# A change to a kernel

A Trainium2 kernel in Tile for eight cores. Each change is traced through the code before it is run; then its result is given, and at the end why.

## The inputs

From the reference program:

~~~python
kernel_name = 'mk_xattn_seq_d1_seqx_r4_8824ba'
~~~

The reference program's inputs, by name, type and shape, before any split over the cores:

~~~text
x: bfloat16 [8, 512, 320]
ctx_2048: bfloat16 [8, 64, 512]
fside_S_0: bfloat16 [512]
L0_xattn_W_q: bfloat16 [320, 320]
L0_xattn_W_k: bfloat16 [512, 320]
L0_xattn_W_v: bfloat16 [512, 320]
L0_xattn_W_k_ip: bfloat16 [512, 320]
L0_xattn_W_v_ip: bfloat16 [512, 320]
L0_xattn_W_out: bfloat16 [320, 320]
L0_xattn_b_out: bfloat16 [320]
~~~

## The kernel

This version passes the check below.

~~~python
import numpy as np
import ml_dtypes
from concourse import mybir
from concourse.libnrt import PhysicalAddress, logical_to_physical_core_id
from concourse.kernels.custom_comms.operand import get_peer_info
ET = mybir.EngineType
AF = mybir.ActivationFunctionType
ALU = mybir.AluOpType
AX = mybir.AxisListType
BF = mybir.dt.bfloat16
F32 = mybir.dt.float32
H, DH, T, NIP = 20, 16, 60, 4
NPAIR = H // 2
C = 320
E = 512
NJ = 4
def input_shard_spec():
    return {
        "x": (("core_a", "core_b", "hbm"), None, None),
        "ctx_2048": (("core_a", "core_b", "hbm"), None, None),
    }
def _consts():
    p = np.arange(128)
    ident = np.eye(128)
    mask8 = (p[:, None] // 16 == np.arange(8)[None, :]).astype(np.float32)
    maskA = ((p[:, None] // 16) % 2 == np.arange(2)[None, :]).astype(np.float32)
    maskV = ((p[:, None] // 64 == np.arange(2)[None, :]) & (p[:, None] % 64 < T)).astype(np.float32)
    maskG = ((p[:, None] // 64 == p[None, :] // 64) & (p[:, None] % 64 < T) & (p[None, :] % 64 < T)).astype(np.float32)
    sel = np.zeros((4, 32, 3, 2, 64), np.float32)
    for g in range(4):
        for c in range(3 if g < 2 else 2):
            for i in range(2):
                sel[g, g * 6 + c * 2 + i, c, i, :T] = 1.0
    a = np.concatenate([ident, mask8, maskA, maskV], 1).astype(ml_dtypes.bfloat16)
    b = np.concatenate([maskG, sel.reshape(128, 384)], 1).astype(ml_dtypes.bfloat16)
    return a, b
def kernel(tc, ins, outs):
    nc = tc.nc
    out = outs[0]
    x, ctx, fs = ins["x"], ins["ctx_2048"], ins["fside_S_0"]
    Wq, Wk, Wv = ins["L0_xattn_W_q"], ins["L0_xattn_W_k"], ins["L0_xattn_W_v"]
    Wki, Wvi, Wo, bo = (ins["L0_xattn_W_k_ip"], ins["L0_xattn_W_v_ip"], ins["L0_xattn_W_out"], ins["L0_xattn_b_out"])
    ca, cs = _consts()
    ca_d = nc.inline_tensor(ca, name="ca_const")
    cs_d = nc.inline_tensor(cs, name="cs_const")
    with (
        tc.sbuf_pool(name="cst", bufs=1) as cp,
        tc.sbuf_pool(name="wk", bufs=4) as wp,
        tc.psum_pool(name="ps", bufs=3) as pp,
        tc.psum_pool(name="pq", bufs=2) as pq,
        tc.psum_pool(name="pu", bufs=2) as pu,
    ):
        def ct(shape, name, dt=BF):
            return cp.tile(shape, dt, name=name)
        def bank(dt=F32, name="bank", t="s"):
            pool = {"a": pp, "s": pq, "u": pu}[t]
            return pool.tile([128, 512 if dt == F32 else 1024], dt, name=name, tag=t)
        xs = [ct([128, 2, 384], f"xs{h}") for h in range(2)]
        cx = ct([64, E], "cx")
        wq = ct([128, 3, 384], "wq")
        wk = ct([128, 4, 384], "wk_")
        wv = ct([128, 4, C], "wv")
        wki = ct([128, 4, 384], "wki")
        wvi = ct([128, 4, 384], "wvi")
        wo = ct([128, 3, C], "wo")
        wf = ct([128, C], "wf")
        cst = ct([128, 140], "cst")
        cst2 = ct([128, 512], "cst2")
        fmb = ct([128, NJ], "fmb")
        fm = ct([128, NJ], "fm", F32)
        ident = cst[:, 0:128]
        mask8 = cst[:, 128:136]
        maskA = cst[:, 136:138]
        maskV = cst[:, 138:140]
        maskG = cst2[:, 0:128]
        sel = cst2[:, 128:512].rearrange("p (c m) -> p c m", c=3)
        with tc.manual_schedule(engines={ET.PE, ET.DVE, ET.Activation, ET.Pool, ET.SP}):
            xv = x[0].rearrange("(p j) c -> p j c", j=NJ)
            nc.sync.dma_start(out=cst[:], in_=ca_d[:, :])
            nc.scalar.dma_start(out=wk[:, :, 0:C], in_=Wk.rearrange("(k p) c -> p k c", p=128))
            nc.sync.dma_start(out=cx[:], in_=ctx[0])
            nc.sync.dma_start(out=xs[0][:, :, 0:C], in_=xv[:, 0:2, :])
            nc.sync.dma_start(out=wq[:, 0:2, 0:C], in_=Wq[0:256, :].rearrange("(k p) c -> p k c", p=128))
            nc.sync.dma_start(out=wq[0:64, 2, 0:C], in_=Wq[256:320, :])
            nc.scalar.dma_start(out=cst2[:], in_=cs_d[:, :])
            nc.sync.dma_start(out=wv[:], in_=Wv.rearrange("(k p) c -> p k c", p=128))
            nc.sync.dma_start(out=xs[1][:, :, 0:C], in_=xv[:, 2:4, :])
            nc.sync.dma_start(out=wki[:, :, 0:C], in_=Wki.rearrange("(k p) c -> p k c", p=128))
            nc.sync.dma_start(out=wvi[:, :, 0:C], in_=Wvi.rearrange("(k p) c -> p k c", p=128))
            nc.sync.dma_start(out=fmb[:], in_=fs.rearrange("(p j) -> p j", j=NJ))
            nc.sync.dma_start(out=wo[:, 0:2, :], in_=Wo[0:256, :].rearrange("(k p) c -> p k c", p=128))
            nc.sync.dma_start(out=wo[0:64, 2, :], in_=Wo[256:320, :])
            nc.scalar.preload_act_table_set("natural_log_exp_and_others")
            warm = ct([128, 512], "warm")
            nc.vector.memset(warm[:], 0.0)
            wb = bank(name="wb")
            for _ in range(8):
                nc.tensor.matmul(wb[:], lhsT=warm[:, 0:128], rhs=warm[:], start=True, stop=True)
            for h in range(2):
                nc.vector.memset(xs[h][:, :, C:384], 0.0)
            nc.vector.memset(wq[:, :, C:384], 0.0)
            nc.vector.memset(wq[64:128, 2, :], 0.0)
            nc.vector.memset(wk[:, :, C:384], 0.0)
            m = ct([128, NJ, 32], "m")
            nc.vector.memset(m[:], 0.0)
            oxt = [ct([128, 384], f"oxt{j}") for j in range(NJ)]
            oxi = [ct([128, 128], f"oxi{j}") for j in range(NJ)]
            nc.gpsimd.memset(wki[:, :, C:384], 0.0)
            nc.gpsimd.memset(wvi[:, :, C:384], 0.0)
            nc.gpsimd.memset(wo[64:128, 2, :], 0.0)
            nc.gpsimd.memset(wf[:], 0.0)
            nc.gpsimd.dma_start(out=wf[80:81, :], in_=bo[None, :])
            ones = ct([128, 128], "ones")
            nc.gpsimd.memset(ones[:], 1.0)
            for j in range(NJ):
                nc.vector.memset(oxt[j][:, C:384], 0.0)
                nc.vector.memset(oxi[j][:, 80:128], 0.0)
                nc.vector.memset(oxi[j][:, 80:81], 1.0)
            kb = ct([128, 3, 2, 64], "kb")
            ctp = bank(BF, "ctp", "u")
            for k in range(4):
                nc.tensor.transpose(ctp[:, k * 64:(k + 1) * 64], cx[:, k * 128:(k + 1) * 128], ident[0:64, 0:64])
            cT = ct([128, 4, 2, 64], "cT")
            ctv = ctp[:, 0:256].rearrange("p (k t) -> p k t", k=4)
            nc.vector.tensor_copy(cT[:, :, 0, :], ctv)
            nc.scalar.copy(cT[:, :, 1, :], ctv)
            xT = [ct([128, 3, 128], f"xT{j}") for j in range(NJ)]
            qT = [ct([128, 3, 128], f"qT{j}") for j in range(NJ)]
            def x_transpose(j, eng):
                tp = bank(BF, "xtp", "u")
                for c in range(3):
                    nc.tensor.transpose(tp[:, c * 128:(c + 1) * 128], xs[j // 2][:, j % 2, c * 128:(c + 1) * 128], ident)
                dst = xT[j][:].rearrange("p c s -> p (c s)")
                if eng == "v":
                    nc.vector.tensor_copy(dst, tp[:, 0:384])
                else:
                    nc.scalar.copy(dst, tp[:, 0:384])
            def q_proj(j):
                qp = bank(name="qp", t="u")
                for c in range(3):
                    for k in range(3):
                        nc.tensor.matmul(qp[:, c * 128:(c + 1) * 128], lhsT=wq[:, k, c * 128:(c + 1) * 128], rhs=xT[j][:, k, :], start=(k == 0), stop=(k == 2))
                nc.scalar.copy(qT[j][:].rearrange("p c s -> p (c s)"), qp[:, 0:384])
            def scores_max(j, pair):
                g0 = 2 * pair
                sx = [bank(name="sx", t="a") for _ in range(2)]
                for c in range(3 if g0 == 0 else 2):
                    for g in (g0, g0 + 1):
                        nc.tensor.matmul(sx[g - g0][:, c * 128:(c + 1) * 128], lhsT=qT[j][32 * g:32 * g + 32, c, :],
                                         rhs=kb[32 * g:32 * g + 32, c], start=True, stop=True, tile_position=(32 * g, 0))
                nh = 6 if g0 == 0 else 4
                for g in (g0, g0 + 1):
                    nc.vector.tensor_reduce(
                        out=m[:, j, g * 6:g * 6 + nh],
                        in_=sx[g - g0][:, 0:nh * 64].rearrange("p (h t) -> p h t", t=64)[:, :, 0:T],
                        axis=AX.X, op=ALU.max, negate=True)
            nb = pu.tile([128, 512], F32, name="nb", tag="nb", bufs=1)
            def n2(j):
                return nb[:, j * H:(j + 1) * H]
            def ipS(j):
                return nb[:, 80 + j * 80:160 + j * 80]
            PT, UU = {}, {}
            MT = {}
            def max_t(j):
                mtp = bank(BF, "mtp")
                for g in range(4):
                    nc.tensor.transpose(mtp[32 * g:32 * g + 32, 0:128], m[:, j, :], ident)
                mT = wp.tile([128, 128], BF, name="mT")
                nc.scalar.copy(mT[:], mtp[:, 0:128])
                MT[j] = mT
                PT[j] = []
            def expo(j, pair):
                g0 = 2 * pair
                mT = MT[j]
                sts = [bank(name="st") for _ in range(2)]
                nc_ = 3 if g0 == 0 else 2
                for c in range(nc_):
                    for s_ in range(2):
                        for g in (g0, g0 + 1):
                            rows = slice(32 * g, 32 * g + 32)
                            dst = sts[g - g0][:, c * 128:(c + 1) * 128]
                            if s_ == 0:
                                nc.tensor.matmul(dst, lhsT=sel[rows, c, :], rhs=mT[rows, :], start=True, stop=False, tile_position=(32 * g, 0))
                            else:
                                nc.tensor.matmul(dst, lhsT=kb[rows, c], rhs=qT[j][rows, c, :], start=False, stop=True, tile_position=(32 * g, 0))
                for g in (g0, g0 + 1):
                    n = nc_ * 128
                    pt = wp.tile([128, 384], BF, name=f"pt{g}")
                    nc.scalar.activation(pt[:, 0:n], sts[g - g0][:, 0:n], AF.Exp, scale=0.25)
                    PT[j].append(pt)
            def values(j, offload):
                u = pu.tile([128, 512], F32, name="u", tag="u", bufs=2)
                UU[j] = u
                for g in range(4):
                    n = 384 if g < 2 else 256
                    pt = PT[j][g]
                    yp = bank(name="yp", t="a")
                    nc.tensor.matmul(yp[:, 0:n], lhsT=g2[:], rhs=pt[:, 0:n], start=True, stop=True)
                    py = wp.tile([128, 384], BF, name=f"py{g}", bufs=3)
                    if offload and g == 3:
                        ys = wp.tile([128, 256], BF, name="ys", bufs=2)
                        nc.scalar.copy(ys[:], yp[:, 0:n])
                        nc.gpsimd.tensor_tensor(out=py[:, 0:n], in0=ys[:], in1=pt[:, 0:n], op=ALU.mult)
                    else:
                        nc.vector.tensor_tensor(out=py[:, 0:n], in0=yp[:, 0:n], in1=pt[:, 0:n], op=ALU.mult)
                    for c in range(3 if g < 2 else 2):
                        pr = 4 * c + g
                        nc.tensor.matmul(u[:, pr * 42:(pr + 1) * 42], lhsT=pt[:, c * 128:(c + 1) * 128], rhs=vb[:, pr], start=True, stop=True)
                    PT[j][g] = (pt, py)
            def norms(j):
                for g in range(4):
                    for c in range(3 if g < 2 else 2):
                        pr = 4 * c + g
                        nc.tensor.matmul(nb[:, j * H + 2 * pr:j * H + 2 * pr + 2], lhsT=PT[j][g][1][:, c * 128:(c + 1) * 128], rhs=maskV, start=True, stop=True)
            def ip_scores(j):
                for c in range(3):
                    nn = 32 if c < 2 else 16
                    nc.tensor.matmul(nb[:, 80 + j * 80 + 32 * c:80 + j * 80 + 32 * c + nn], lhsT=qT[j][:, c, :],
                                     rhs=kip[:, c].rearrange("p h n -> p (h n)")[:, 0:nn], start=True, stop=True)
            kip = ct([128, 3, 8, 4], "kip")
            vip = ct([128, 3, 8, 4], "vip")
            def ip_proj(w, dst, nm):
                ip = bank(name="ip", t="u")
                for c in range(3):
                    for k in range(4):
                        nc.tensor.matmul(ip[:, c * 4:(c + 1) * 4], lhsT=w[:, k, c * 128:(c + 1) * 128], rhs=cT[:, k, 0, T:64], start=(k == 0), stop=(k == 3))
                sm = ct([128, 12], nm)
                nc.scalar.copy(sm[:], ip[:, 0:12])
                nc.gpsimd.tensor_tensor(
                    out=dst[:],
                    in0=sm[:].rearrange("p (c n) -> p c n", c=3).unsqueeze(2).to_broadcast([128, 3, 8, 4]),
                    in1=mask8.unsqueeze(1).unsqueeze(3).to_broadcast([128, 3, 8, 4]),
                    op=ALU.mult)
            os_ = [ct([128, C], f"o{j}") for j in range(NJ)]
            W, F, EE = {}, {}, {}
            def fin_a(j):
                uv = UU[j][:, 0:420].rearrange("p (h e) -> p h e", e=21)
                w0 = wp.tile([128, H], F32, name="w0")
                nc.scalar.activation(w0[:], uv[:, :, 16], AF.Square, scale=1e-12)
                nc.vector.tensor_tensor(out=w0[:], in0=n2(j), in1=w0[:], op=ALU.max)
                w1 = wp.tile([128, H], F32, name="w1")
                nc.scalar.activation(w1[:], w0[:], AF.Ln)
                nc.scalar.activation(w1[:], w1[:], AF.Exp, scale=-0.5)
                W[j] = w1
            def text_out(j, offload):
                uv = UU[j][:, 0:420].rearrange("p (h e) -> p h e", e=21)
                rec = wp.tile([128, H], F32, name="rec")
                nc.vector.reciprocal(rec[:], uv[:, :, 16])
                dst = oxt[j][:, 0:C].rearrange("p (h d) -> p h d", d=DH)
                rb = rec[:].unsqueeze(2).to_broadcast([128, H, DH])
                if offload:
                    us = wp.tile([128, H, DH], F32, name="us", bufs=2)
                    nc.scalar.copy(us[:], uv[:, :, 0:DH])
                    nc.gpsimd.tensor_tensor(out=dst, in0=us[:], in1=rb, op=ALU.mult)
                else:
                    nc.vector.tensor_tensor(out=dst, in0=uv[:, :, 0:DH], in1=rb, op=ALU.mult)
            def fin_b(j):
                uv = UU[j][:, 0:420].rearrange("p (h e) -> p h e", e=21)
                f = wp.tile([128, H, NIP], F32, name="f")
                fv = f[:].rearrange("p h n -> p (h n)")
                nc.vector.tensor_tensor(out=f[:], in0=uv[:, :, 17:21], in1=W[j][:].unsqueeze(2).to_broadcast([128, H, NIP]), op=ALU.mult)
                nc.vector.scalar_tensor_tensor(out=fv, in0=ipS(j), scalar=0.25, in1=fv, op0=ALU.mult, op1=ALU.add)
                mx = wp.tile([128, H], F32, name="mx")
                nc.vector.tensor_reduce(out=mx[:], in_=f[:], axis=AX.X, op=ALU.max)
                nc.vector.tensor_tensor(out=f[:], in0=f[:], in1=mx[:].unsqueeze(2).to_broadcast([128, H, NIP]), op=ALU.subtract)
                e = wp.tile([128, H, NIP], F32, name="e")
                nc.scalar.activation(e[:], f[:], AF.Exp)
                EE[j] = e
            def fin_c(j):
                e = EE[j]
                se = wp.tile([128, H], F32, name="se")
                nc.vector.tensor_reduce(out=se[:], in_=e[:], axis=AX.X, op=ALU.add)
                nc.vector.reciprocal(se[:], se[:])
                nc.vector.scalar_tensor_tensor(
                    out=oxi[j][:, 0:80].rearrange("p (h n) -> p h n", n=NIP), in0=e[:],
                    scalar=fm[:, j:j + 1],
                    in1=se[:].unsqueeze(2).to_broadcast([128, H, NIP]), op0=ALU.mult, op1=ALU.mult)
            OT = {}
            def out_a(j):
                otp = bank(BF, "otp")
                for k in range(3):
                    nc.tensor.transpose(otp[:, k * 128:(k + 1) * 128], oxt[j][:, k * 128:(k + 1) * 128], ident)
                oT = wp.tile([128, 4, 128], BF, name="oT")
                nc.scalar.copy(oT[:, 0:3].rearrange("p k s -> p (k s)"), otp[:, 0:384])
                fp = bank(name="fp", t="a")
                for k in range(3):
                    nc.tensor.matmul(fp[:, 0:C], lhsT=oT[:, k, :], rhs=wo[:, k, :], start=(k == 0), stop=False)
                OT[j] = (oT, fp)
            def out_b(j):
                oT, fp = OT[j]
                otp = bank(BF, "otp2")
                nc.tensor.transpose(otp[:, 0:128], oxi[j][:], ident)
                nc.scalar.copy(oT[:, 3], otp[:, 0:128])
                for c in range(3):
                    w_ = 128 if c < 2 else 64
                    nc.tensor.matmul(fp[:, c * 128:c * 128 + w_], lhsT=xT[j][:, c, :], rhs=ident[:, 0:w_], start=False, stop=False)
                nc.tensor.matmul(fp[:, 0:C], lhsT=oT[:, 3, :], rhs=wf[:], start=False, stop=True)
                nc.scalar.copy(os_[j][:], fp[:, 0:C])
            x_transpose(0, "v")
            kp = bank(name="kp", t="u")
            for c in range(3):
                for k in range(4):
                    nc.tensor.matmul(kp[:, c * 64:(c + 1) * 64], lhsT=wk[:, k, c * 128:(c + 1) * 128], rhs=cT[:, k, 0, :], start=(k == 0), stop=(k == 3))
            nc.vector.tensor_tensor(
                out=kb[:],
                in0=kp[:, 0:192].rearrange("p (c t) -> p c t", c=3).unsqueeze(2).to_broadcast([128, 3, 2, 64]),
                in1=maskA.unsqueeze(1).unsqueeze(3).to_broadcast([128, 3, 2, 64]),
                op=ALU.mult)
            nc.vector.memset(kb[:, :, :, T:64], 0.0)
            q_proj(0)
            x_transpose(1, "v")
            x_transpose(2, "v")
            x_transpose(3, "v")
            scores_max(0, 0)
            q_proj(1)
            scores_max(0, 1)
            q_proj(2)
            scores_max(1, 0)
            max_t(0)
            q_proj(3)
            scores_max(1, 1)
            expo(0, 0)
            gp = bank(name="gp", t="u")
            for k in range(4):
                nc.tensor.matmul(gp[:, 0:128], lhsT=cT[:, k], rhs=cT[:, k], start=(k == 0), stop=(k == 3))
            gs = ct([128, 128], "gs", F32)
            nc.scalar.copy(gs[:], gp[:, 0:128])
            sqc = ct([128, 4, 4], "sqc")
            nc.gpsimd.tensor_tensor(out=sqc[:], in0=cT[:, :, 0, T:64], in1=cT[:, :, 0, T:64], op=ALU.mult)
            g2 = ct([128, 128], "g2")
            nc.gpsimd.tensor_tensor(out=g2[:], in0=gs[:], in1=maskG, op=ALU.mult)
            np_ = bank(name="np_", t="u")
            for k in range(4):
                nc.tensor.matmul(np_[:, 0:4], lhsT=ones[:], rhs=sqc[:, k, :], start=(k == 0), stop=(k == 3))
            rn = ct([128, 4], "rn", F32)
            rn2 = ct([128, 4], "rn2", F32)
            nc.vector.tensor_scalar(rn[:], np_[:, 0:4], 1e-24, 4.0, ALU.max, ALU.mult)
            expo(0, 1)
            nc.scalar.activation(rn[:], rn[:], AF.Ln)
            nc.scalar.activation(rn2[:], rn[:], AF.Exp, scale=-0.5)
            vp = bank(name="vp", t="u")
            for k in range(4):
                nc.tensor.matmul(vp[:, 0:C], lhsT=cT[:, k], rhs=wv[:, k, :], start=(k == 0), stop=(k == 3))
            vs = ct([128, C], "vs")
            nc.scalar.copy(vs[:], vp[:, 0:C])
            vb = ct([128, NPAIR, 2, 21], "vb")
            nc.gpsimd.tensor_tensor(
                out=vb[:, :, :, 0:DH],
                in0=vs[:].rearrange("p (a i d) -> p a i d", a=NPAIR, i=2),
                in1=maskV.unsqueeze(1).unsqueeze(3).to_broadcast([128, NPAIR, 2, DH]),
                op=ALU.mult)
            nc.gpsimd.tensor_copy(vb[:, :, :, 16], maskV.unsqueeze(1).to_broadcast([128, NPAIR, 2]))
            tn = ct([128, 2, 4], "tn", F32)
            rt = ct([128, 4], "rt", F32)
            nc.gpsimd.tensor_tensor(out=rt[:], in0=gs[:, T:64], in1=rn2[:], op=ALU.mult)
            nc.gpsimd.tensor_tensor(
                out=tn[:], in0=rt[:].unsqueeze(1).to_broadcast([128, 2, 4]),
                in1=maskV.unsqueeze(2).to_broadcast([128, 2, 4]), op=ALU.mult)
            nc.gpsimd.tensor_copy(vb[:, :, :, 17:21], tn[:].unsqueeze(1).to_broadcast([128, NPAIR, 2, 4]))
            nc.gpsimd.tensor_copy(fm[:], fmb[:])
            max_t(1)
            scores_max(2, 0)
            expo(1, 0)
            scores_max(2, 1)
            ip_proj(wki, kip, "kips")
            expo(1, 1)
            max_t(2)
            scores_max(3, 0)
            expo(2, 0)
            scores_max(3, 1)
            ip_proj(wvi, vip, "vips")
            expo(2, 1)
            for j in range(NJ):
                ip_scores(j)
            values(0, True)
            max_t(3)
            expo(3, 0)
            wp_ = bank(name="wp_")
            for c in range(3):
                nr = 32 if c < 2 else 16
                nc.tensor.matmul(wp_[32 * c:32 * c + nr, 0:C], lhsT=vip[:, c].rearrange("p h n -> p (h n)")[:, 0:nr], rhs=wo[:, c, :], start=True, stop=True)
            nc.scalar.copy(wf[0:80, :], wp_[0:80, 0:C])
            expo(3, 1)
            values(1, True)
            norms(0)
            fin_a(0)
            text_out(0, True)
            fin_b(0)
            fin_c(0)
            values(2, True)
            norms(1)
            out_a(0)
            out_b(0)
            fin_a(1)
            text_out(1, True)
            fin_b(1)
            fin_c(1)
            values(3, False)
            norms(2)
            out_a(1)
            out_b(1)
            fin_a(2)
            text_out(2, False)
            norms(3)
            fin_a(3)
            fin_b(2)
            text_out(3, False)
            fin_c(2)
            fin_b(3)
            out_a(2)
            out_b(2)
            out_a(3)
            fin_c(3)
            out_b(3)
        rv = [ct([128, 8, C], f"rv{j}") for j in range(NJ)]
        oall = out.rearrange("b (p j) c -> p b j c", j=NJ)
        with tc.collective(replica_groups=[list(range(8))], shared_outs=[r[:] for r in rv], sems=NJ) as cc:
            for arm in tc.SwitchCoreId([ET.Pool, ET.SP], n=128):
                r = arm.logical % 8
                dst = arm.logical - r
                core = lambda q: PhysicalAddress.from_phys(logical_to_physical_core_id(dst + q))
                info = get_peer_info(arm.pa, core(0))
                if r != 0:
                    for j in range(NJ):
                        cc.remote_dma(rv[j][:, r, :], os_[j][:], remote_sem=cc.sems[j],
                                      pid=info.peer_pid, routing_id=info.peer_routing_id,
                                      dma_engine_mask=info.peer_dma_mask)
                else:
                    cc.wait_entry_barrier(synchronizes=[r_[:] for r_ in rv])
                    tot = sum(get_peer_info(core(q), core(0)).peer_dma_mask.bit_count() for q in range(1, 8))
                    for j in range(NJ):
                        nc.sync.dma_start(out=oall[:, 0, j, :], in_=os_[j][:])
                        cc.wait_inc(cc.sems[j], tot, acquire=[rv[j][:]])
                        nc.sync.dma_start(out=oall[:, 1:8, j, :], in_=rv[j][:, 1:8, :])
~~~

## The check

Each version is built for the chip and then run in the instruction-level simulator with its race detector on. The run must end, and the outputs must be finite and agree with the reference within bounds. A version can fail by a data race, a semaphore race, a deadlock, NaN or inf, wrong values, a read of memory that it has not written, or a refusal by the build. The simulator fills memory that was never written with NaN and refuses most reads of bytes that still belong to an earlier tile. Tile gives a tile its slot at its first write; tiles of one tag take their slots in the order in which the code first writes them, while other ready work may be reordered; a deadlock over slots is found when the kernel is built. The race detector takes semaphore waits and drains, with what follows from them, as order. Queue order serves between TensorE's matmuls and transposes, except in the row-tile case below; on another engine it does not order a compute instruction's write after an earlier compute instruction's read, whatever the distance. It also counts as data races, when nothing orders them, two engines on one PSUM bank and 32-partition quadrant, reads included; two matmuls from different row tiles of one tiling mode into one bank and quadrant; and two Pool instructions in which different Q7 cores both read or both write the same 16 partitions, the cores being counted from each operand's start partition. A wait on an engine's compute instruction covers its earlier compute instructions. Most reads of SBUF or PSUM bytes last written under another tensor's name are refused, padding included.

## Change 1, to the kernel above

~~~diff
--- before.py
+++ after.py
@@ -47,8 +47,8 @@
         tc.sbuf_pool(name="cst", bufs=1) as cp,
         tc.sbuf_pool(name="wk", bufs=4) as wp,
         tc.psum_pool(name="ps", bufs=3) as pp,
-        tc.psum_pool(name="pq", bufs=2) as pq,
-        tc.psum_pool(name="pu", bufs=2) as pu,
+        tc.psum_pool(name="pq", bufs=3) as pq,
+        tc.psum_pool(name="pu", bufs=1) as pu,
     ):
         def ct(shape, name, dt=BF):
             return cp.tile(shape, dt, name=name)
@@ -83,8 +83,8 @@
             nc.sync.dma_start(out=wq[:, 0:2, 0:C], in_=Wq[0:256, :].rearrange("(k p) c -> p k c", p=128))
             nc.sync.dma_start(out=wq[0:64, 2, 0:C], in_=Wq[256:320, :])
             nc.scalar.dma_start(out=cst2[:], in_=cs_d[:, :])
+            nc.sync.dma_start(out=xs[1][:, :, 0:C], in_=xv[:, 2:4, :])
             nc.sync.dma_start(out=wv[:], in_=Wv.rearrange("(k p) c -> p k c", p=128))
-            nc.sync.dma_start(out=xs[1][:, :, 0:C], in_=xv[:, 2:4, :])
             nc.sync.dma_start(out=wki[:, :, 0:C], in_=Wki.rearrange("(k p) c -> p k c", p=128))
             nc.sync.dma_start(out=wvi[:, :, 0:C], in_=Wvi.rearrange("(k p) c -> p k c", p=128))
             nc.sync.dma_start(out=fmb[:], in_=fs.rearrange("(p j) -> p j", j=NJ))
@@ -117,7 +117,8 @@
                 nc.vector.memset(oxi[j][:, 80:128], 0.0)
                 nc.vector.memset(oxi[j][:, 80:81], 1.0)
             kb = ct([128, 3, 2, 64], "kb")
-            ctp = bank(BF, "ctp", "u")
+            misc = bank(name="misc", t="u")
+            ctp = misc[:, 352:480].bitcast(BF)
             for k in range(4):
                 nc.tensor.transpose(ctp[:, k * 64:(k + 1) * 64], cx[:, k * 128:(k + 1) * 128], ident[0:64, 0:64])
             cT = ct([128, 4, 2, 64], "cT")
@@ -126,17 +127,16 @@
             nc.scalar.copy(cT[:, :, 1, :], ctv)
             xT = [ct([128, 3, 128], f"xT{j}") for j in range(NJ)]
             qT = [ct([128, 3, 128], f"qT{j}") for j in range(NJ)]
-            def x_transpose(j, eng):
-                tp = bank(BF, "xtp", "u")
-                for c in range(3):
-                    nc.tensor.transpose(tp[:, c * 128:(c + 1) * 128], xs[j // 2][:, j % 2, c * 128:(c + 1) * 128], ident)
-                dst = xT[j][:].rearrange("p c s -> p (c s)")
-                if eng == "v":
-                    nc.vector.tensor_copy(dst, tp[:, 0:384])
-                else:
-                    nc.scalar.copy(dst, tp[:, 0:384])
+            def x_transpose(h):
+                tp = bank(BF, "xtp")
+                for jj in range(2):
+                    for c in range(3):
+                        nc.tensor.transpose(tp[:, jj * 384 + c * 128:jj * 384 + (c + 1) * 128], xs[h][:, jj, c * 128:(c + 1) * 128], ident)
+                return tp
+            def x_evac(tp, j):
+                nc.vector.tensor_copy(xT[j][:].rearrange("p c s -> p (c s)"), tp[:, (j % 2) * 384:(j % 2 + 1) * 384])
             def q_proj(j):
-                qp = bank(name="qp", t="u")
+                qp = bank(name="qp")
                 for c in range(3):
                     for k in range(3):
                         nc.tensor.matmul(qp[:, c * 128:(c + 1) * 128], lhsT=wq[:, k, c * 128:(c + 1) * 128], rhs=xT[j][:, k, :], start=(k == 0), stop=(k == 2))
@@ -154,7 +154,7 @@
                         out=m[:, j, g * 6:g * 6 + nh],
                         in_=sx[g - g0][:, 0:nh * 64].rearrange("p (h t) -> p h t", t=64)[:, :, 0:T],
                         axis=AX.X, op=ALU.max, negate=True)
-            nb = pu.tile([128, 512], F32, name="nb", tag="nb", bufs=1)
+            nb = pu.tile([128, 512], F32, name="nb", tag="nb")
             def n2(j):
                 return nb[:, j * H:(j + 1) * H]
             def ipS(j):
@@ -162,7 +162,7 @@
             PT, UU = {}, {}
             MT = {}
             def max_t(j):
-                mtp = bank(BF, "mtp")
+                mtp = nb[:, 400:464].bitcast(BF)
                 for g in range(4):
                     nc.tensor.transpose(mtp[32 * g:32 * g + 32, 0:128], m[:, j, :], ident)
                 mT = wp.tile([128, 128], BF, name="mT")
@@ -189,8 +189,6 @@
                     nc.scalar.activation(pt[:, 0:n], sts[g - g0][:, 0:n], AF.Exp, scale=0.25)
                     PT[j].append(pt)
             def values(j, offload):
-                u = pu.tile([128, 512], F32, name="u", tag="u", bufs=2)
-                UU[j] = u
                 for g in range(4):
                     n = 384 if g < 2 else 256
                     pt = PT[j][g]
@@ -203,10 +201,14 @@
                         nc.gpsimd.tensor_tensor(out=py[:, 0:n], in0=ys[:], in1=pt[:, 0:n], op=ALU.mult)
                     else:
                         nc.vector.tensor_tensor(out=py[:, 0:n], in0=yp[:, 0:n], in1=pt[:, 0:n], op=ALU.mult)
+                    PT[j][g] = (pt, py)
+            def uval(j):
+                u = pu.tile([128, 512], F32, name="u", tag="u")
+                UU[j] = u
+                for g in range(4):
                     for c in range(3 if g < 2 else 2):
                         pr = 4 * c + g
-                        nc.tensor.matmul(u[:, pr * 42:(pr + 1) * 42], lhsT=pt[:, c * 128:(c + 1) * 128], rhs=vb[:, pr], start=True, stop=True)
-                    PT[j][g] = (pt, py)
+                        nc.tensor.matmul(u[:, pr * 42:(pr + 1) * 42], lhsT=PT[j][g][0][:, c * 128:(c + 1) * 128], rhs=vb[:, pr], start=True, stop=True)
             def norms(j):
                 for g in range(4):
                     for c in range(3 if g < 2 else 2):
@@ -219,8 +221,8 @@
                                      rhs=kip[:, c].rearrange("p h n -> p (h n)")[:, 0:nn], start=True, stop=True)
             kip = ct([128, 3, 8, 4], "kip")
             vip = ct([128, 3, 8, 4], "vip")
-            def ip_proj(w, dst, nm):
-                ip = bank(name="ip", t="u")
+            def ip_proj(w, dst, nm, off):
+                ip = misc[:, off:off + 12]
                 for c in range(3):
                     for k in range(4):
                         nc.tensor.matmul(ip[:, c * 4:(c + 1) * 4], lhsT=w[:, k, c * 128:(c + 1) * 128], rhs=cT[:, k, 0, T:64], start=(k == 0), stop=(k == 3))
@@ -296,8 +298,9 @@
                     nc.tensor.matmul(fp[:, c * 128:c * 128 + w_], lhsT=xT[j][:, c, :], rhs=ident[:, 0:w_], start=False, stop=False)
                 nc.tensor.matmul(fp[:, 0:C], lhsT=oT[:, 3, :], rhs=wf[:], start=False, stop=True)
                 nc.scalar.copy(os_[j][:], fp[:, 0:C])
-            x_transpose(0, "v")
-            kp = bank(name="kp", t="u")
+            tp0 = x_transpose(0)
+            x_evac(tp0, 0)
+            kp = misc[:, 0:192]
             for c in range(3):
                 for k in range(4):
                     nc.tensor.matmul(kp[:, c * 64:(c + 1) * 64], lhsT=wk[:, k, c * 128:(c + 1) * 128], rhs=cT[:, k, 0, :], start=(k == 0), stop=(k == 3))
@@ -308,19 +311,13 @@
                 op=ALU.mult)
             nc.vector.memset(kb[:, :, :, T:64], 0.0)
             q_proj(0)
-            x_transpose(1, "v")
-            x_transpose(2, "v")
-            x_transpose(3, "v")
+            x_evac(tp0, 1)
+            q_proj(1)
+            tp1 = x_transpose(1)
+            x_evac(tp1, 2)
+            x_evac(tp1, 3)
             scores_max(0, 0)
-            q_proj(1)
-            scores_max(0, 1)
-            q_proj(2)
-            scores_max(1, 0)
-            max_t(0)
-            q_proj(3)
-            scores_max(1, 1)
-            expo(0, 0)
-            gp = bank(name="gp", t="u")
+            gp = misc[:, 192:320]
             for k in range(4):
                 nc.tensor.matmul(gp[:, 0:128], lhsT=cT[:, k], rhs=cT[:, k], start=(k == 0), stop=(k == 3))
             gs = ct([128, 128], "gs", F32)
@@ -329,16 +326,24 @@
             nc.gpsimd.tensor_tensor(out=sqc[:], in0=cT[:, :, 0, T:64], in1=cT[:, :, 0, T:64], op=ALU.mult)
             g2 = ct([128, 128], "g2")
             nc.gpsimd.tensor_tensor(out=g2[:], in0=gs[:], in1=maskG, op=ALU.mult)
-            np_ = bank(name="np_", t="u")
+            q_proj(2)
+            scores_max(0, 1)
+            q_proj(3)
+            scores_max(1, 0)
+            max_t(0)
+            expo(0, 0)
+            scores_max(1, 1)
+            np_ = misc[:, 320:324]
             for k in range(4):
                 nc.tensor.matmul(np_[:, 0:4], lhsT=ones[:], rhs=sqc[:, k, :], start=(k == 0), stop=(k == 3))
             rn = ct([128, 4], "rn", F32)
             rn2 = ct([128, 4], "rn2", F32)
             nc.vector.tensor_scalar(rn[:], np_[:, 0:4], 1e-24, 4.0, ALU.max, ALU.mult)
             expo(0, 1)
+            scores_max(2, 0)
             nc.scalar.activation(rn[:], rn[:], AF.Ln)
             nc.scalar.activation(rn2[:], rn[:], AF.Exp, scale=-0.5)
-            vp = bank(name="vp", t="u")
+            vp = bank(name="vp")
             for k in range(4):
                 nc.tensor.matmul(vp[:, 0:C], lhsT=cT[:, k], rhs=wv[:, k, :], start=(k == 0), stop=(k == 3))
             vs = ct([128, C], "vs")
@@ -359,53 +364,56 @@
             nc.gpsimd.tensor_copy(vb[:, :, :, 17:21], tn[:].unsqueeze(1).to_broadcast([128, NPAIR, 2, 4]))
             nc.gpsimd.tensor_copy(fm[:], fmb[:])
             max_t(1)
-            scores_max(2, 0)
             expo(1, 0)
             scores_max(2, 1)
-            ip_proj(wki, kip, "kips")
+            ip_proj(wki, kip, "kips", 324)
             expo(1, 1)
+            scores_max(3, 0)
             max_t(2)
-            scores_max(3, 0)
             expo(2, 0)
             scores_max(3, 1)
-            ip_proj(wvi, vip, "vips")
+            ip_proj(wvi, vip, "vips", 336)
             expo(2, 1)
             for j in range(NJ):
                 ip_scores(j)
             values(0, True)
             max_t(3)
+            uval(0)
             expo(3, 0)
+            values(1, True)
+            expo(3, 1)
+            norms(0)
+            fin_a(0)
             wp_ = bank(name="wp_")
             for c in range(3):
                 nr = 32 if c < 2 else 16
                 nc.tensor.matmul(wp_[32 * c:32 * c + nr, 0:C], lhsT=vip[:, c].rearrange("p h n -> p (h n)")[:, 0:nr], rhs=wo[:, c, :], start=True, stop=True)
             nc.scalar.copy(wf[0:80, :], wp_[0:80, 0:C])
-            expo(3, 1)
-            values(1, True)
-            norms(0)
-            fin_a(0)
             text_out(0, True)
             fin_b(0)
+            uval(1)
             fin_c(0)
             values(2, True)
             norms(1)
+            fin_a(1)
             out_a(0)
             out_b(0)
-            fin_a(1)
             text_out(1, True)
             fin_b(1)
+            uval(2)
             fin_c(1)
             values(3, False)
             norms(2)
+            fin_a(2)
             out_a(1)
             out_b(1)
-            fin_a(2)
             text_out(2, False)
+            fin_b(2)
+            uval(3)
             norms(3)
+            fin_c(2)
             fin_a(3)
-            fin_b(2)
             text_out(3, False)
-            fin_c(2)
             fin_b(3)
             out_a(2)
             out_b(2)
~~~

### Trace

1. Hunks in the diff's order.
 - Pools: `pq` 2 to 3 banks, `pu` 2 to 1.
 - The `xs[1]` load moves ahead of the `wv` load on SP.
 - `misc` (tag "u") is created; `ctp` becomes a bf16 view of its columns 352:480.
 - `x_transpose(h)` does two blocks in one "s" bank, `x_evac` copies each half; `qp` moves to tag "s".
 - `nb` loses its own `bufs=1`; `mtp` becomes `nb[:, 400:464].bitcast(BF)`.
 - `values` loses the `u` matmuls, which go to the new `uval(j)`.
 - `ip_proj` writes `misc` at 324 or 336; `kp`, `gp`, `np_` use `misc` at 0:192, 192:320, 320:324; `vp` moves to "s".
 - The call order changes throughout the schedule.

2. Bank count. `pp` tag "a" takes 3, `pq` tag "s" takes 3, `pu` has tags "u" and "nb" with one each: 3 + 3 + 2 = 8. The Trainium skill's PSUM page gives 8 banks per partition, so the sum fits exactly. Before it was 3 + 2 + 2 + 1 = 8. SBUF tiles do not change.

3. Do the pieces of `misc` overlap? `kp` 0:192, `gp` 192:320, `np_` 320:324, the two `ip` areas 324:336 and 336:348, `ctp` 352:480. The last is 128 fp32 columns, so 256 bf16 columns, and `ctp[:, k * 64:(k + 1) * 64]` ends at 256. All are disjoint and end below 512. In `nb`, `n2` covers 0:80, `ipS(3)` covers 320:400, and `mtp` covers 400:464, 128 bf16 columns. These are disjoint too.

4. Can a shared bank damage an accumulation? By the skill's PSUM page a `start` matmul clears the written bits of the whole bank on its quadrants, not data, and a 2-byte transpose clears likewise. In this kernel such harm needs another `start` matmul or a 2-byte transpose in the bank between a group's first and last matmul. In `misc`, the `kp` loop runs k = 0..3 for each c before the next c; `gp`, `np_` and `ip` loops are each contiguous in code, and the PE order inside `tc.manual_schedule` is the written one. In `nb`, `norms` and `ip_scores` are single matmuls with `start=True, stop=True`, so a later `max_t` transpose clears bits that nobody needs. Finished sums keep their data.

5. Are the new transposes legal? Both `ctp` and `mtp` are bf16 views, matching the bf16 inputs. Their starts, 1408 and 1600 bytes, are word aligned, with unit step and even counts, so each pair of elements fills an aligned word. `tp` in `x_transpose` reaches column 2 × 384 = 768 of 1024 bf16, inside one bank. `x_evac` uses `(j % 2) * 384`: j = 0 and 2 read 0:384, j = 1 and 3 read 384:768, which matches `xs[h][:, jj]`.

6. Two engines on one bank? `misc` is read by DVE (`kp`, `np_`, half of `ctp`) and ACT (`ctp`, `gs`, `ip`) while PE writes other columns. All views belong to one tile, and same-bank pairs of engines within a tensor are serialized. Between DVE's `kp` read and ACT's `gs` copy stands PE's `gp` write; between `gs` and DVE's `rn` stands the `np_` write. In `nb`, ACT's copy in `max_t(3)` and DVE's `n2(0)` read are separated by `norms(0)`. Closed by these intervening accesses and the per-tensor tracking.

7. Single slot of tag "u": is there a wait on something later in program order? Sequence: `misc`, u0, u1, u2, u3.
 - `misc` is last read by the copy in `ip_proj(wvi, vip, "vips", 336)`, before `uval(0)`.
 - u0 is read in `fin_a(0)`, `text_out(0)`, `fin_b(0)`; `uval(1)` comes straight after `fin_b(0)`.
 - u1: `fin_a(1)`, `text_out(1)`, `fin_b(1)` precede `uval(2)`.
 - u2: `fin_a(2)`, `text_out(2)`, `fin_b(2)` precede `uval(3)`.
 - u3: its readers all follow and nothing takes the slot after it.
 Every release lies earlier in code, so no cycle forms.

8. Tag "s", 3 slots: `wb`, tp0, qp0, qp1, tp1, qp2, qp3, then the `st` pairs, `vp`, `wp_`, `otp`. qp1 is the fourth and takes `wb`'s slot, whose accessors are the warm matmuls only. tp1 can take tp0's slot, since `x_evac(tp0, 1)` stands before `q_proj(1)`. Later tiles are each evacuated by the call that creates them. Tag "a": `fp` lives from `out_a(j)` to `out_b(j)` with no `sx` or `yp` first written between; the yp and sx tiles are read in their own calls. No cycle.

9. Row tiles: does a new slot order put two row tiles in one bank unguarded? `expo` and `scores_max` keep one bank for each g of a pair. A reused slot was read by ACT or DVE beforehand, and that release orders the previous writers; `wb` is followed by full-row work. `mtp` uses four column groups with all 128 rows, not row tiles. Closed.

10. `wk` rotation. `pt{g}` has 4 buffers for four j, so no pt is recycled before `uval(3)`. `py{g}` has 3: `values(3)` needs py0 back, and `norms(0)`, its last reader, precedes. `mT`, `w1`, `f`, `e` have 4 each. `us` and `ys` have 2, read at once by Pool.

11. Are operands produced before use under the new order?
 - `max_t(0)` follows `scores_max(0, 0)` and `(0, 1)`.
 - `max_t(1)` follows `(1, 0)` and `(1, 1)`.
 - `max_t(2)` follows `(2, 0)`, now after `expo(0, 1)`, and `(2, 1)`.
 - `max_t(3)` follows both of j = 3.
 - Each `scores_max(j, ...)` follows `q_proj(j)`, and `xT[2]`, `xT[3]` are evacuated before `q_proj(2)`.
 - `uval(j)` indexes `PT[j][g][0]`, a tuple only after `values(j)`: true for 0, 1, 2 and 3. `vb` is complete before `uval(0)`, and `g2` before `values(0)`.
 - `norms(3)` follows `values(3)`; `fin_a(3)` follows `uval(3)` and `norms(3)`.
 - `wf` rows 0:80 are written from `wp_` before `out_b(0)`; `vip` exists by then.
 - `fin_c(2)` precedes `out_b(2)`, and `fin_c(3)` precedes `out_b(3)`.

12. Unwritten reads. `mT` copies 128 bf16 columns on all partitions, and g = 0..3 writes every 32-row group. `ip` columns are all written for c = 0..2. `u` reads go to 420 columns; pairs 0..9 of 42 cover exactly that. The moved `xs[1]` load only changes SP issue order; its reader depends on it by tile tracking.

13. Weighing: no step leaves an open fault. The riskiest new access is the `max_t(j)` transpose into `nb` beside norms and scores; it closes by disjoint columns 400:464 and the absence of any open group there. Next is the single "u" slot, closed by `fin_b(j - 1)` preceding `uval(j)`. A small doubt remains over the sliced bitcast views. The forecast is that the version passes.

Verdict before the run: it passes the check (chance of passing: 87 in 100).

### Result

The version passed the check.

## Why change 1 passed

A near version deadlocked:

~~~text
concourse.bass_interp.DeadlockException: Deadlock detected!
Tile u_620 (needed by I-625, InstMatmult from kernel.py::208) is waiting for a slot of tag 'u' (without tag= or offset=, a tile's tag is its name) of pool 'pu' (bufs=1); all of that tag's slots are held by u_548.
If the tiles on a line above must be live at the same time, raise bufs= for their tag or give some of them another tag.
Core 0, ins I-626, InstMatmult from kernel.py::208 deadlocked waiting for instruction I-625, InstMatmult from kernel.py::208 to start in instruction I-626
[cut]
~~~

From that version to this one:

~~~diff
--- before.py
+++ after.py
@@ -190,6 +190,4 @@
                     PT[j].append(pt)
             def values(j, offload):
-                u = pu.tile([128, 512], F32, name="u", tag="u")
-                UU[j] = u
                 for g in range(4):
                     n = 384 if g < 2 else 256
@@ -204,8 +202,12 @@
                     else:
                         nc.vector.tensor_tensor(out=py[:, 0:n], in0=yp[:, 0:n], in1=pt[:, 0:n], op=ALU.mult)
+                    PT[j][g] = (pt, py)
+            def uval(j):
+                u = pu.tile([128, 512], F32, name="u", tag="u")
+                UU[j] = u
+                for g in range(4):
                     for c in range(3 if g < 2 else 2):
                         pr = 4 * c + g
-                        nc.tensor.matmul(u[:, pr * 42:(pr + 1) * 42], lhsT=pt[:, c * 128:(c + 1) * 128], rhs=vb[:, pr], start=True, stop=True)
-                    PT[j][g] = (pt, py)
+                        nc.tensor.matmul(u[:, pr * 42:(pr + 1) * 42], lhsT=PT[j][g][0][:, c * 128:(c + 1) * 128], rhs=vb[:, pr], start=True, stop=True)
             def norms(j):
                 for g in range(4):
@@ -377,5 +379,10 @@
             values(0, True)
             max_t(3)
+            uval(0)
             expo(3, 0)
+            values(1, True)
+            expo(3, 1)
+            norms(0)
+            fin_a(0)
             wp_ = bank(name="wp_")
             for c in range(3):
@@ -383,30 +390,29 @@
                 nc.tensor.matmul(wp_[32 * c:32 * c + nr, 0:C], lhsT=vip[:, c].rearrange("p h n -> p (h n)")[:, 0:nr], rhs=wo[:, c, :], start=True, stop=True)
             nc.scalar.copy(wf[0:80, :], wp_[0:80, 0:C])
-            expo(3, 1)
-            values(1, True)
-            norms(0)
-            fin_a(0)
             text_out(0, True)
             fin_b(0)
+            uval(1)
             fin_c(0)
             values(2, True)
             norms(1)
+            fin_a(1)
             out_a(0)
             out_b(0)
-            fin_a(1)
             text_out(1, True)
             fin_b(1)
+            uval(2)
             fin_c(1)
             values(3, False)
             norms(2)
+            fin_a(2)
             out_a(1)
             out_b(1)
-            fin_a(2)
             text_out(2, False)
+            fin_b(2)
+            uval(3)
             norms(3)
+            fin_c(2)
             fin_a(3)
-            fin_b(2)
             text_out(3, False)
-            fin_c(2)
             fin_b(3)
             out_a(2)
~~~

The place most likely to break is tag "u" of `pu`, which change 1 cuts to one bank and which `misc` and all four `u` tiles share. A new `u` can take the slot only after the last reader of the old one, `fin_b`. The line that keeps this right is `uval(1)` directly after `fin_b(0)`, and likewise `uval(2)` and `uval(3)` after `fin_b(1)` and `fin_b(2)`.

In the near version `values(j)` created `u`, and `values(1, True)` stood before `norms(0)` and `fin_a(0)`. The message says `u_620` waits for tag 'u' (bufs=1), held by `u_548`; by the written order these are the tiles of j = 1 and j = 0, since `values(1, True)` is the first call that asks for the slot while a `u` holds it. The slot is freed by `fin_a(0)`, `text_out(0)` and `fin_b(0)`. `fin_a(0)` needs `norms(0)`, whose matmuls stand behind the blocked `u` matmuls on TensorE under `tc.manual_schedule`, so the cycle closes.

The deciding rule comes from the message (one slot, still held) together with the written order in the code. Before change 1, `bufs=2` protected the same order: `values(1)` took the second bank, and `values(2)` came after `fin_b(0)`. The near version gave no program, so nothing reached a chip.

The trace in hindsight. One detail of step 6 is false: DVE reads all of `ctp`, not half, because both copies into `cT` take the whole of `ctv`. No PE write stands between those two reads, so only the serializing of same-bank engine pairs within one tile orders them; the step's conclusion holds. Step 7 decided it: each new `u` follows the `fin_b` of the one before, and `misc` is last read in the second `ip_proj`. Recounted: 3 + 3 + 1 + 1 = 8 banks; `ctp` is 256 bf16 columns; pairs 0 to 9 of 42 fill 420 columns; `qp1` is the fourth "s" tile. The pass settles, for the simulator, the "small doubt" of step 13 over the sliced bitcast views, and the slot orders of steps 7, 8 and 10. Behaviour on a chip is not run.

To carry over. When a change cuts a PSUM tag to one bank under a manual schedule, check that every first write of its next tile stands after the last reader of the previous tile, including the work on the writing engine that those readers need.
